# A change to a kernel

A Trainium2 kernel in raw Bass. Each change is traced through the code before it is run; then its result is given, and at the end why.

## The inputs

From the reference program:

~~~python
kernel_name = 'mk_sandwich_d2_jaxref_r8_11ab31'
~~~

The reference program's inputs, by name, type and shape:

~~~text
L0_attn_resid: float32 [1, 1024, 512]
L0_attn_Wq: float32 [512, 512]
L0_attn_Wk: float32 [512, 128]
L0_attn_Wv: float32 [512, 128]
L0_attn_Wo: float32 [512, 512]
L0_ffn_qweight_gu: uint32 [64, 2752]
L0_ffn_qzeros_gu: uint32 [4, 344]
L0_ffn_scales_gu: float32 [4, 2752]
L0_ffn_g_idx_gu: int32 [512]
L0_ffn_qweight_down: uint32 [172, 512]
L0_ffn_qzeros_down: uint32 [10, 64]
L0_ffn_scales_down: float32 [10, 512]
L0_ffn_g_idx_down: int32 [1376]
L1_attn_w_q: float32 [512, 4096]
L1_attn_w_k: float32 [512, 1024]
L1_attn_w_v: float32 [512, 1024]
L1_attn_w_o: float32 [4096, 512]
L1_ffn_W_base: float32 [512, 512]
L1_ffn_b_base: float32 [512]
L1_ffn_W_router: float32 [8, 512]
L1_ffn_lora_A: float32 [8, 16, 512]
L1_ffn_lora_B: float32 [8, 512, 16]
~~~

## The kernel

This version passes the check below. Parts that the changes do not touch are left out, as marked.

~~~python
from contextlib import ExitStack, contextmanager
import concourse.bass as bass
import concourse.mybir as mybir
F32 = mybir.dt.float32
F32R = mybir.dt.float32r
I32 = mybir.dt.int32
U32 = mybir.dt.uint32
ALU = mybir.AluOpType
ACT = mybir.ActivationFunctionType
AX = mybir.AxisListType
P = 128
T = 1024
D = 512
KT = D // P
TB = T // P
HALF = 512
# ... lines 17 to 23 left out
INTER = 1376
NIBBLES = 8
GU_GROUPS = 4
DN_GROUPS = INTER // 128
FT = -(-INTER // P)
# ... lines 29 to 32 left out
class Core:
    def __init__(self, nc, ctx):
        self.nc, self.own = nc, []
        self.banks = [ctx.enter_context(nc.psum_tensor(f"bank{i}", [P, HALF], F32)) for i in range(4)]
        self.slots = [ctx.enter_context(nc.psum_tensor(f"slot{i}", [P, 2 * HALF], F32)) for i in range(2)]
    def sem(self, name):
        handle = self.nc.alloc_semaphore(name=name)
        self.own.append(handle)
        return handle
    @contextmanager
    def stage(self, name):
        before, self.own = self.own, []
# ... lines 45 to 51 left out
    ident, mask, eps, ones = tensors
# ... lines 53 to 65 left out
def seam(core, name, consts, acc, xh, xl, x_src, x_dst, residual, last, ahead=(), on_pool=None):
    nc = core.nc
    ident, mask, eps, ones = consts
    src = x_src.rearrange("(b p) d -> p b d", p=P)
    dst = x_dst.rearrange("(b p) d -> p b d", p=P) if x_dst is not None else None
    with core.stage(name) as sb:
        x_in = sb("x_in", [P, TB, D]) if residual else acc
        xn = sb("xn", [P, TB, D])
        stats = [sb(f"stats{i}", [P, TB, 6]) for i in range(2)]
        mv = [sb(f"mv{i}", [P, TB, 2]) for i in range(2)]
        std = [sb(f"std{i}", [P, TB]) for i in range(2)]
        rstd = [sb(f"rstd{i}", [P, TB]) for i in range(2)]
        shift = sb("shift", [P, TB])
        x_loaded = [core.sem(f"{name}_x_loaded{h}") for h in range(2)]
        stored = core.sem(f"{name}_stored")
# ... lines 81 to 84 left out
        x_new = core.sem(f"{name}_x_new")
        x_new_dve = core.sem(f"{name}_x_new_dve")
        shifted = core.sem(f"{name}_shifted")
        xn_ready = core.sem(f"{name}_xn_ready")
# ... lines 89 to 93 left out
        with nc.Block() as block:
# ... lines 95 to 139 left out
                def statistics(i, h, ready):
                    blocks = range(h * hb, (h + 1) * hb)
                    for b in blocks:
                        ready(b)
                        dve.bn_stats(stats[i][:, b, :], acc[:, b, :]).then_inc(stat, 1)
                    for n, b in enumerate(blocks):
                        dve.wait_ge(stat, count[0] + n + 1)
                        dve.bn_aggr(mv[i][:, b, :], stats[i][:, b, :]).then_inc(stat, 1)
                    count[0] += 2 * hb
                def root(i, h, n):
                    dve.wait_ge(std_ready, n)
                    dve.reciprocal(rstd[i][:, h * hb:(h + 1) * hb], std[i][:, h * hb:(h + 1) * hb]).then_inc(stat, 1)
                    count[0] += 1
                    dve.wait_ge(stat, count[0])
# ... lines 154 to 185 left out
            def _(pe):
                if last:
                    return
                for n in range(2 * KT):
# ... lines 190 to 192 left out
                    for b in range(hb):
                        pe.wait_ge(xn_ready, h * hb + b + 1)
                        t = pe.transpose(core.banks[n % 4][:, b * P:(b + 1) * P], xn[:, h * hb + b, k * P:(k + 1) * P],
                                         ident[:, :])
# ... lines 197 to 208 stand in the diff
        self.std = [small(i, 2) for i in range(2)]
        self.rstd = [small(i, 3) for i in range(2)]
        self.shift = [small(i, 4) for i in range(2)]
        sem = lambda n: core.sem(f"{name}_{n}")
        self.x_loaded = [sem(f"x_loaded{i}") for i in range(self.RING)]
        self.stored = [sem(f"stored{i}") for i in range(self.RING)]
        self.summed = [sem(f"summed{i}") for i in range(2)]
        self.spread = [sem(f"spread{i}") for i in range(2)]
# ... lines 217 to 246 stand in the diff
    def scalar(self, act, s):
# ... lines 248 to 255 stand in the diff
        if 0 <= b < TB:
# ... lines 257 to 269 stand in the diff
        dve.bn_aggr(self.mv[i][:, b, :], self.stats[i][:, b, :]).then_inc(self.spread[i], 1)
# ... lines 271 to 276 stand in the diff
    def vector(self, dve, s):
        last = self.turned_to is None
        if s < TB:
# ... lines 280 to 307 stand in the diff
            pe.wait_ge(self.lo, b - 1)
        for k in range(KT):
# ... lines 310 to 313 left out
        mm = pe.matmul(out, w, m, start=start and n == 0, stop=stop and n == len(pairs) - 1)
# ... lines 315 to 317 left out
class Layer0Weights:
    NW = 2 * D + 3 * P
    SW = D + 2 * P
    def __init__(self, raw, cos, sin, io):
        self.raw, self.cos, self.sin = raw, cos, sin
# ... lines 323 to 332 left out
def project_layer0(core, consts, xh, xl, weights, q_scr, k_scr, v32, k_stack, q_first):
    nc = core.nc
    ident, mask, eps, ones = consts
    raw, cos, sin, NW, SW = weights.raw, weights.cos, weights.sin, weights.NW, weights.SW
    QK = D // P + 1
    with core.stage("p0") as sb:
        wh = sb("wh", [P, KT, NW], F32R)
        wl = sb("wl", [P, KT, NW], F32R)
# ... lines 341 to 346 left out
        w_hi = core.sem("p0_w_hi")
# ... lines 348 to 546 left out
    tiles = [it for it in pe if it[0] == "S"]
# ... lines 548 to 550 left out
    home, after, users, at = [], [], [None] * 4, 0
# ... lines 552 to 565 left out
    ident, mask, eps, ones = consts
    UNITS, RING, PT, QBUFS = 2 * KV, RING0, PT0, 3
# ... lines 568 to 581 left out
        low = [sb(f"low{i}", [P, GH, 4]) for i in range(LEAD0 + 1)]
        mm = [sb(f"mm{i}", [P, P]) for i in range(2)]
# ... lines 584 to 590 left out
        zeros_set = core.sem("a0_zeros_set")
# ... lines 592 to 753 left out
def attention(core, name, layer, consts, acc, xh, xl, io):
    nc = core.nc
    ident, mask, eps, ones = consts
# ... lines 757 to 817 left out
    with core.stage(name) as sb:
# ... lines 819 to 821 left out
        low = sb("low", [P, NB, 4])
# ... lines 823 to 827 left out
        wo_h = sb("wo_h", [P, AJ, D], F32R)
        wo_l = sb("wo_l", [P, AJ, D], F32R)
# ... lines 830 to 841 left out
            k_stack = sb("k_stack", [DQ, KV, T], F32R)
# ... lines 843 to 856 left out
        w_hi = core.sem(f"{name}_w_hi")
# ... lines 858 to 869 left out
        acc_zero = core.sem(f"{name}_acc_zero")
# ... lines 871 to 881 left out
        read = lambda g, n: g * N + (N0 + n + 1 + 2)
# ... lines 883 to 904 left out
        with nc.Block() as block:
# ... lines 906 to 911 left out
                def load(g, what, j):
                    if what == "kv":
                        sp.wait_ge(kv_split, g + (j + 1))
                        for s, w in enumerate((io["wk"], io["wv"])):
                            sp.dma_start(wkv_raw[:, :, s * P:(s + 1) * P],
                                         w.rearrange("(k p) n -> p k n", p=P)[:, :, bass.ds(g * P + j * P, P)]).then_inc(kv_loaded, 16)
                    elif what == "q":
                        sp.wait_ge(q_split, g * GH + (j + 1))
                        sp.dma_start(wq_raw[:, j % 2, :, :], io["wq"].rearrange("(k p) n -> p k n", p=P)
                                     [:, :, bass.ds(g * (GH * P) + j * P, P)]).then_inc(q_loaded[j % 2], 16)
                    else:
                        sp.wait_ge(wo_split, g * GH + (j + 1))
                        sp.dma_start(wo_raw[:, j % 2, :],
                                     io["wo"][bass.ds(g * (GH * P) + j * P, P), :]).then_inc(wo_loaded[j % 2], 16)
# ... lines 926 to 1045 left out
                def high(g, n, count, dst, scale):
                    act.wait_ge(slot_full, full(g, n))
                    act.activation(dst, slot_of(n)[:, :], ACT.Copy, scale=scale).then_inc(hi_done, 1)
# ... lines 1049 to 1200 left out
            def _(pe):
# ... lines 1202 to 1319 left out
                    item(0, place_start, it)
# ... lines 1321 to 1329 stand in the diff
    def spread_rows(src, out, rows, cols):
        sp.dma_start(out, src.unsqueeze(1).to_broadcast([rows // NIBBLES, NIBBLES, cols])).then_inc(sem, 16)
    for k in range(KT):
        for s in range(2):
# ... lines 1334 to 1340 stand in the diff
    with core.stage("s1") as sb:
        at_h, at_l = sb("at_h", [P, KT, T], F32R), sb("at_l", [P, KT, T], F32R)
        at_banks = [core.slots[n // 2][:, n % 2 * HALF:(n % 2 + 1) * HALF] for n in range(4)]
        out_bank = lambda b: core.banks[b % 2]
        hot_gu, zero_gu, hot_dn, sel_gu, sel_dn = (tables[n] for n in ("hot_gu", "zero_gu", "hot_dn", "sel_gu", "sel_dn"))
        shift, raw, nibble = tables["shift"], tables["raw"], tables["nibble"]
# ... lines 1347 to 1357 stand in the diff
        zq_loaded, scale_loaded, raw_loaded = core.sem("s1_zq_loaded"), core.sem("s1_scale_loaded"), core.sem("s1_raw_loaded")
        sel_zero, hots_zero = core.sem("s1_sel_zero"), core.sem("s1_hots_zero")
        id_step, hots_set, hots_turned, hot_copied = (core.sem(f"s1_{n}") for n in ("id_step", "hots_set", "hots_turned", "hot_copied"))
# ... lines 1361 to 1377 stand in the diff
                sp.dma_start(shift[:, :], io["shift"]).then_inc(group_loaded, 16)
# ... lines 1379 to 1381 left out
                sp.dma_start(ids[32 + FT - 1:32 + FT, 0:F_LAST],
                             io["idx_dn"][(FT - 1) * P:INTER].rearrange("(a p) -> a p", a=1)).then_inc(ids_loaded, 16)
# ... lines 1384 to 1392 stand in the diff
                pool.memset(sel_dn[:, :].bitcast(F32), 0.0).then_inc(sel_zero, 1)
                pool.memset(zero_gu[0:64, :].bitcast(F32), 0.0).then_inc(sel_zero, 1)
# ... lines 1395 to 1398 left out
                pool.wait_ge(scale_lo, 1)
# ... lines 1400 to 1407 stand in the diff
                    act.wait_ge(at_turned, n + 1)
                    k, cols = n % KT, slice(n // KT * HALF, (n // KT + 1) * HALF)
                    act.activation(at_h[:, k, cols], at_banks[n % 4], ACT.Copy).then_inc(at_hi, 1)
# ... lines 1411 to 1413 left out
                act.wait_ge(sel_zero, 3)
                act.activation(sel_dn[0:GROUPS, :], scale_dn, ACT.Copy).then_inc(scale_hi, 1)
# ... lines 1416 to 1430 stand in the diff
            def _(dve):
                def low(n):
# ... lines 1433 to 1481 stand in the diff
                    k, h = n % KT, n // KT
                    if n >= 4:
                        pe.wait_ge(at_lo, n - 3)
# ... lines 1485 to 1494 stand in the diff
                project(0)
# ... lines 1496 to 1500 left out
                for b in range(TB):
                    if b < len(HOT_BANKS):
                        if b == 0:
# ... lines 1504 to 1514 stand in the diff
    CHUNKS = 3
    with core.stage("f0") as sb:
        hot_tile = sb("hot_tile", [P, 2, P], F32R)
        hot_gu, zero_gu, hot_dn, sel_gu, sel_dn = (tables[n] for n in ("hot_gu", "zero_gu", "hot_dn", "sel_gu", "sel_dn"))
# ... lines 1519 to 1530 stand in the diff
            "selected",
            "diff_done",
# ... lines 1533 to 1542 left out
        ADDED = 8 + 8 * (FT - 1)
        ahead_loaded = core.sem("f0_ahead_loaded")
        way = Seam(core, "s2", consts, x_src, x_dst, lambda b: acc[:, b, :], lambda eng, b: eng.wait_ge(S["added"], ADDED + b + 1),
                   Seam.tiles(sb), (xh, xl), (core.banks[2], core.banks[3]))
# ... lines 1547 to 1565 left out
        with nc.Block() as block:
            @block.sync
            def _(sp):
# ... lines 1569 to 1578 left out
                way.sync(sp)
                sp.wait_ge(ahead_loaded, 16 * len(ahead))
# ... lines 1581 to 1587 stand in the diff
                    pool.sem_inc(S["own_pool"], 1)
                    pool.tensor_tensor(l, flat(weight[:, (par + c) % 2, :], c, F), h.bitcast(F32),
                                       ALU.subtract).then_inc(S["w_lo"], 1)
                def body(f, par, F, F_next):
                    for h in range(2):
# ... lines 1593 to 1596 left out
                        pool.sem_inc(S["own_pool"], 1)
                        pool.tensor_tensor(hl[0:F, cols], hid[0:F, h, :], hh[0:F, cols].bitcast(F32),
# ... lines 1599 to 1606 stand in the diff
            @block.scalar
# ... lines 1608 to 1614 stand in the diff
                    act.activation(h, flat(weight[:, (par + c) % 2, :], c, F), ACT.Copy).then_inc(S["w_hi"], 1)
                def body(f, par, F, F_next):
                    for h in range(2):
# ... lines 1618 to 1625 left out
                        act.wait_ge(S["dn"], f * 8 + (4 * h + 4))
# ... lines 1627 to 1644 stand in the diff
                        dve.tensor_scalar(nibble[:, par, :], raw[:, par, :], shift[:, 0:1], 15, ALU.logical_shift_right,
                                          ALU.bitwise_and).then_inc(S["unpacked"], 1)
# ... lines 1647 to 1652 left out
                def weights(f, par, c, F):
                    n = (par + c) % 2
                    begin = first_tile(f)
                    dve.wait_ge(S["selected"], f * CHUNKS + (c + 1 + CHUNKS))
                    dve.wait_ge(S["unpacked"], f + (2 if F == P else 3))
                    if not begin or c:
                        dve.wait_ge(S["weight_done"], f * CHUNKS + c)
                    dve.tensor_tensor(flat(diff[:, n, :], c, F), chunk(nibble, par, c, F), flat(zero_bank, c, F),
                                      ALU.subtract).then_inc(S["diff_done"], 1)
                    dve.wait_ge(S["diff_done"], f * CHUNKS + (c + 1))
                    if not begin or c == 2:
                        dve.wait_ge(S["w_lo"], f * CHUNKS + (c - 1))
                    dve.tensor_tensor(flat(weight[:, n, :], c, F), flat(diff[:, n, :], c, F), flat(scale_bank, c, F),
                                      ALU.mult).then_inc(S["weight_done"], 1)
# ... lines 1667 to 1674 left out
                def body(f, par, F, F_next):
                    if F_next:
                        unpack(f + 1, 1 - par, F_next)
                    for h in range(2):
# ... lines 1679 to 1681 left out
                        if h == 0 and not first_tile(f):
                            for b in range(4, 8):
                                add(f - 1, b)
                    if F_next:
# ... lines 1686 to 1701 stand in the diff
                        pe.wait_ge(S["weight_done"], f * CHUNKS + c)
                    if c == 2:
                        pe.wait_ge(S["hot_copied"], f + 1)
                        hot = hot_tile[:, par, 0:F]
                        pe.matmul(zero_bank[0:F, :], hot[64:64 + GD, :], sel_dn[64:64 + GD, :], start=True, stop=True)
                        mm = pe.matmul(scale_bank[0:F, :], hot[0:32 + GD, :], sel_dn[0:32 + GD, :], start=True, stop=True)
                    else:
                        pe.sem_inc(S["own_pe"], 1)
                        for i in range(2):
                            hot = hot_gu[:, (2 * c + i) * P:(2 * c + i + 1) * P]
                            cols = bass.ds(f * P, F)
                            zo, so = (b[:, i * 2 * P:(i + 1) * 2 * P].rearrange("p (s n) -> p s n", s=2)[:, :, 0:F]
                                      for b in (zero_bank, scale_bank))
                            pe.matmul(zo, zero_gu[0:64 + GD, (2 * c + i) * P:(2 * c + i + 1) * P], sel_gu[0:64 + GD, :, cols], start=True, stop=True)
                            mm = pe.matmul(so, hot[0:32 + GD, :], sel_gu[0:32 + GD, :, cols], start=True, stop=True)
                    mm.then_inc(S["selected"], 1)
# ... lines 1718 to 1726 left out
                def body(f, par, F, F_next):
# ... lines 1728 to 1741 left out
                            down(f - 1, 1 - par, 1, P)
# ... lines 1743 to 1750 stand in the diff
                    way.tensor(pe, b)
# ... lines 1752 to 1757 left out
         "before": sb("m_before", [P, EXPERTS, EXPERTS])}
# ... lines 1759 to 1765 left out
def lora_mixture(core, consts, acc, xh, xl, inputs):
    nc = core.nc
    ident, mask, eps, ones = consts
    ER = EXPERTS * RANK
    with core.stage("m") as sb:
        wb, la, wr, lb, bias, before = (inputs[n] for n in ("wb", "la", "wr", "lb", "bias", "before"))
        NW = D + ER + EXPERTS
# ... lines 1773 to 1835 left out
                def step(ins):
                    steps[0] += 1
                    ins.then_inc(r, 1)
                    dve.wait_ge(r, steps[0])
# ... lines 1840 to 1925 left out
def program(nc, io, out):
    with ExitStack() as ctx, ExitStack() as ctx_w:
        core = Core(nc, ctx)
        sb = lambda n, shape, dt=F32: ctx.enter_context(nc.sbuf_tensor(n, shape, dt))
        ident, mask, eps, ones = sb("ident", [P, P]), sb("mask", [P, T]), sb("eps", [P, 1]), sb("ones", [P, P])
        consts = (ident, mask, eps, ones)
        acc = sb("acc", [P, TB, D])
# ... lines 1933 to 1938 stand in the diff
                nc.sbuf_tensor("q_first", [P, 2, GH, HALF], F32R) as q_first:
            with nc.sbuf_tensor("xh0", [P, KT, T], F32R) as xh, nc.sbuf_tensor("xl0", [P, KT, T], F32R) as xl:
                with nc.sbuf_tensor("w0", [P, KT, Layer0Weights.NW], F32) as raw, nc.sbuf_tensor("cos", [P, T], F32) as cos, \
                        nc.sbuf_tensor("sin", [P, T], F32) as sin:
                    weights = Layer0Weights(raw, cos, sin, io)
# ... lines 1944 to 1959 stand in the diff
            ahead = [(wkv_raw[:, :, i * P:(i + 1) * P], io[f"L1_attn_w_{w}"].rearrange("(k p) n -> p k n", p=P)[:, :, 0:P])
# ... lines 1961 to 1999 left out
def kernel(**inputs):
# ... lines 2001 to 2006 left out
    fed = {f"in_{name}": a for name, a in arrays.items()}
    io = {name: nc.dram_tensor(f"in_{name}", a.shape, mybir.dt.from_np(a.dtype), kind="ExternalInput").ap()
# ... lines 2009 to 2013 left out
~~~

## The check

Each version is built for the chip and then run in the instruction-level simulator with its race detector on. The run must end, and the outputs must be finite and agree with the reference within bounds. A version can fail by a data race, a semaphore race, a deadlock, NaN or inf, wrong values, a read of memory that it has not written, or a refusal by the build. The simulator fills memory that was never written with NaN and refuses most reads of bytes that still belong to an earlier tile.

## Change 1, to the kernel above

~~~diff
--- before.py
+++ after.py
@@ -197,12 +197,13 @@
                     t.then_inc(turned, 1)
 class Seam:
     RING = 4
+    STEPS = TB + 3
     def __init__(self, core, name, consts, x_src, x_dst, out, ready, tiles, turned_to=None, turn_banks=None):
         self.ident, _, self.eps, _ = consts
         self.src = x_src.rearrange("(b p) d -> b p d", p=P)
         self.dst = x_dst.rearrange("(b p) d -> b p d", p=P)
         self.out, self.ready, self.turn_banks, self.turned_to = out, ready, turn_banks, turned_to
-        self.x_in, self.x_new, self.xn, self.small = tiles
+        self.x, self.y, self.xn, self.small = tiles
         small = lambda n, i: self.small[:, n * TB * 6 + i * TB:n * TB * 6 + (i + 1) * TB]
         self.stats = [self.small[:, 2 * TB * 6 + i * TB * 6:2 * TB * 6 + (i + 1) * TB * 6].rearrange("p (b s) -> p b s", s=6) for i in range(2)]
         self.mv = [self.small[:, i * TB * 6:i * TB * 6 + 2 * TB].rearrange("p (b s) -> p b s", s=2) for i in range(2)]
@@ -217,30 +218,32 @@
         self.rooted = [sem(f"rooted{i}") for i in range(2)]
         self.inverted = [sem(f"inverted{i}") for i in range(2)]
         self.shifted = [sem(f"shifted{i}") for i in range(2)]
-        self.normed, self.x_ready, self.xn_ready = sem("normed"), sem("x_ready"), sem("xn_ready")
+        self.y_ready, self.x_ready, self.xn_ready = sem("y_ready"), sem("x_ready"), sem("xn_ready")
         self.turned, self.hi, self.lo = sem("turned"), sem("hi"), sem("lo")
     SMALL = 4 * TB * 6
     @staticmethod
     def tiles(sb):
-        return (sb("x_in", [P, Seam.RING, D])[:, :, :], sb("x_new", [P, Seam.RING, D])[:, :, :],
+        return (sb("x", [P, Seam.RING, D])[:, :, :], sb("y", [P, Seam.RING, D])[:, :, :],
                 sb("xn", [P, 2, D])[:, :, :], sb("small", [P, Seam.SMALL])[:, :])
     def load(self, sp, b):
+        r = b % self.RING
         if b >= self.RING:
-            sp.wait_ge(self.x_ready, b - self.RING + 1)
-        sp.dma_start(self.x_in[:, b % self.RING, :], self.src[b]).then_inc(self.x_loaded[b % self.RING], 16)
+            sp.wait_ge(self.stored[r], 16 * (b // self.RING))
+        sp.dma_start(self.x[:, r, :], self.src[b]).then_inc(self.x_loaded[r], 16)
     def sync(self, sp):
         for b in range(TB):
-            if b + self.RING < TB:
-                self.load(sp, b + self.RING)
             sp.wait_ge(self.x_ready, b + 1)
-            sp.dma_start(self.dst[b], self.x_new[:, b % self.RING, :]).then_inc(self.stored[b % self.RING], 16)
+            sp.dma_start(self.dst[b], self.x[:, b % self.RING, :]).then_inc(self.stored[b % self.RING], 16)
+            if b and b - 1 + self.RING < TB:
+                self.load(sp, b - 1 + self.RING)
         for i in range(self.RING):
             sp.wait_ge(self.stored[i], 16 * (TB // self.RING))
     def gpsimd(self, pool, b):
         r = b % self.RING
-        pool.wait_ge(self.x_loaded[r], 16 * (b // self.RING + 1))
-        pool.wait_ge(self.normed, b + 1)
-        pool.tensor_tensor(self.x_new[:, r, :], self.x_new[:, r, :], self.x_in[:, r, :], ALU.add).then_inc(self.x_ready, 1)
+        pool.wait_ge(self.y_ready, b + 1)
+        pool.wait_ge(self.shifted[0], b + 1)
+        pool.tensor_tensor(self.x[:, r, :], self.y[:, r, :], self.shift[0][:, b:b + 1].to_broadcast([P, D]),
+                           ALU.add).then_inc(self.x_ready, 1)
     def root(self, act, i, b):
         act.wait_ge(self.spread[i], b + 1)
         act.activation(self.std[i][:, b:b + 1], self.mv[i][:, b, 1:2], ACT.Sqrt, bias=self.eps[:, 0:1]).then_inc(self.rooted[i], 1)
@@ -248,8 +251,6 @@
         last = self.turned_to is None
         if s < TB:
             self.root(act, 0, s)
-        if not last and 0 <= s - 1 < TB:
-            self.root(act, 1, s - 1)
         if last:
             return
         b = s - 1
@@ -257,13 +258,15 @@
             act.wait_ge(self.shifted[1], b + 1)
             if b >= 2:
                 act.wait_ge(self.turned, b - 1)
-            act.activation(self.xn[:, b % 2, :], self.x_new[:, b % self.RING, :], ACT.Identity, scale=self.rstd[1][:, b:b + 1],
+            act.activation(self.xn[:, b % 2, :], self.y[:, b % self.RING, :], ACT.Identity, scale=self.rstd[1][:, b:b + 1],
                            bias=self.shift[1][:, b:b + 1]).then_inc(self.xn_ready, 1)
         b = s - 2
         if 0 <= b < TB:
             act.wait_ge(self.turned, b + 1)
             act.activation(self.turned_to[0][:, :, b * P:(b + 1) * P], self.turn_banks[b % 2][:, :].rearrange("p (k t) -> p k t", k=KT),
                            ACT.Copy).then_inc(self.hi, 1)
+        if s < TB:
+            self.root(act, 1, s)
     def statistics(self, dve, i, b, x):
         dve.bn_stats(self.stats[i][:, b, :], x).then_inc(self.summed[i], 1)
         dve.wait_ge(self.summed[i], b + 1)
@@ -271,6 +274,7 @@
     def inverse(self, dve, i, b):
         dve.wait_ge(self.rooted[i], b + 1)
         dve.reciprocal(self.rstd[i][:, b:b + 1], self.std[i][:, b:b + 1]).then_inc(self.inverted[i], 1)
+    def shift_of(self, dve, i, b):
         dve.wait_ge(self.inverted[i], b + 1)
         dve.scalar_tensor_tensor(self.shift[i][:, b:b + 1], self.mv[i][:, b, 0:1], -1.0, self.rstd[i][:, b:b + 1],
                                  ALU.mult, ALU.mult).then_inc(self.shifted[i], 1)
@@ -280,28 +284,29 @@
             self.ready(dve, s)
             self.statistics(dve, 0, s, self.out(s))
         if not last and 0 <= s - 1 < TB:
-            dve.wait_ge(self.x_ready, s)
-            self.statistics(dve, 1, s - 1, self.x_new[:, (s - 1) % self.RING, :])
-        if s < TB:
-            dve.wait_ge(self.rooted[0], s + 1)
-            dve.reciprocal(self.rstd[0][:, s:s + 1], self.std[0][:, s:s + 1]).then_inc(self.inverted[0], 1)
-            dve.wait_ge(self.inverted[0], s + 1)
-            if s >= self.RING:
-                dve.wait_ge(self.stored[s % self.RING], 16 * (s // self.RING))
-                if not last:
-                    dve.wait_ge(self.xn_ready, s - self.RING + 1)
-            dve.tensor_scalar(self.x_new[:, s % self.RING, :], self.out(s), self.mv[0][:, s, 0:1], self.rstd[0][:, s:s + 1],
-                              ALU.subtract, ALU.mult).then_inc(self.normed, 1)
-        if last:
-            return
-        if 0 <= s - 1 < TB:
             self.inverse(dve, 1, s - 1)
-        b = s - 2
-        if 0 <= b < TB:
+            self.shift_of(dve, 1, s - 1)
+        b = s - 3
+        if not last and 0 <= b < TB:
             dve.wait_ge(self.hi, b + 1)
             cols = slice(b * P, (b + 1) * P)
             dve.tensor_tensor(self.turned_to[1][:, :, cols], self.turn_banks[b % 2][:, :].rearrange("p (k t) -> p k t", k=KT),
                               self.turned_to[0][:, :, cols].bitcast(F32), ALU.subtract).then_inc(self.lo, 1)
+        if s < TB:
+            r = s % self.RING
+            self.inverse(dve, 0, s)
+            dve.wait_ge(self.x_loaded[r], 16 * (s // self.RING + 1))
+            if s >= self.RING:
+                dve.wait_ge(self.x_ready, s - self.RING + 1)
+                if not last:
+                    dve.wait_ge(self.xn_ready, s - self.RING + 1)
+            dve.wait_ge(self.inverted[0], s + 1)
+            dve.scalar_tensor_tensor(self.y[:, r, :], self.out(s), self.rstd[0][:, s:s + 1], self.x[:, r, :],
+                                     ALU.mult, ALU.add).then_inc(self.y_ready, 1)
+            self.shift_of(dve, 0, s)
+            if not last:
+                dve.wait_ge(self.y_ready, s + 1)
+                self.statistics(dve, 1, s, self.y[:, r, :])
     def tensor(self, pe, b):
         pe.wait_ge(self.xn_ready, b + 1)
         if b >= 2:
@@ -1321,9 +1326,13 @@
                 for u in range(2):
                     unit(0, place_start, True, u)
                 turns(pe, turn)
+ZERO_GU = GU_GROUPS * NIBBLES
+ZERO_ROWS = ZERO_GU + DN_GROUPS * NIBBLES
 def swiglu_tables(sb):
     return {"hot_gu": sb("f0_hot_gu", [P, D], F32R), "zero_gu": sb("f0_zero_gu", [P, D], F32R), "hot_dn": sb("f0_hot_dn", [P, FT * P], F32R),
             "sel_gu": sb("f0_sel_gu", [P, 2, INTER], F32R), "sel_dn": sb("f0_sel_dn", [P, D], F32R),
+            "wh": sb("f0_wh", [P, 2, KT, 2, P], F32R), "wl": sb("f0_wl", [P, 2, KT, 2, P], F32R),
+            "dh": sb("f0_dh", [P, 2, D], F32R), "dl": sb("f0_dl", [P, 2, D], F32R),
             "shift": sb("f0_shift", [P, 1], U32),
             "raw": sb("f0_raw", [P, 2, 3 * HALF], U32), "nibble": sb("f0_nibble", [P, 2, 3 * HALF], U32)}
 def load_nibbles(sp, io, raw, par, f, F, sem):
@@ -1334,7 +1343,7 @@
             spread_rows(io["qgu"][k * 16:(k + 1) * 16, bass.ds(f * P + s * INTER, F)],
                         raw[:, par, (2 * k + s) * P:(2 * k + s) * P + F], P, F)
     spread_rows(io["qdn"][bass.ds(f * (P // NIBBLES), F // NIBBLES), :], raw[0:F, par, 2 * HALF:3 * HALF], F, D)
-def finish_layer0(core, consts, xh, xl, ctxn, wo_h, wo_l, x_src, x_dst, tables, io):
+def finish_layer0(core, consts, xh, xl, ctxn, wo_h, wo_l, x_src, x_dst, tables, io, zeros_scr):
     nc = core.nc
     ident, mask, eps, ones = consts
     GROUPS, TILES = DN_GROUPS, KT + FT
@@ -1347,11 +1356,18 @@
         ids, idf, wrap = sb("ids", [HALF // 8, P], I32), sb("idf", [HALF // 8, P]), sb("wrap", [HALF // 8, P])
         id_of = sb("id_of", [P, TILES])
         group = sb("group", [P, GROUPS])
-        hots = sb("hots", [P, TILES, P])
+        HOT = 80
+        hots = nibble[:, 1, 0:TILES * HOT].bitcast(F32).rearrange("p (t r) -> p t r", r=HOT)
+        spare = raw[:, 1, :].bitcast(F32)
+        x_tile, y_tile = sb("x", [P, Seam.RING, D]), sb("y", [P, Seam.RING, D])
         pack = sb("pack", [P, 2 * INTER + D])
+        diff, weight = pack[:, 0:HALF], pack[:, HALF:3 * HALF].rearrange("p (i n) -> p i n", i=2)
         scale_gu, scale_dn = pack[0:GU_GROUPS, 0:2 * INTER], pack[0:GROUPS, 2 * INTER:2 * INTER + D]
-        bits_gu, bits_dn = pack[64:64 + GU_GROUPS, 0:2 * INTER].bitcast(U32), pack[96:96 + GROUPS, 0:D].bitcast(U32)
-        zq_gu, zq_dn = sb("zq_gu", [P, 2 * INTER // NIBBLES], U32), sb("zq_dn", [P, D // NIBBLES], U32)
+        words, dn_words, per_row = INTER * 2 // NIBBLES // NIBBLES, D // NIBBLES // NIBBLES, INTER // 4
+        zq, bits, zeros = sb("zq", [ZERO_ROWS, words], U32), sb("bits", [ZERO_ROWS, per_row], U32), sb("zeros", [ZERO_ROWS, per_row], F32R)
+        wh, wl, dh, dl = (tables[n] for n in ("wh", "wl", "dh", "dl"))
+        chunk_parts = [(wh[:, 0, 2 * c:2 * c + 2, :, :], wl[:, 0, 2 * c:2 * c + 2, :, :]) for c in range(2)] + [(dh[:, 0, :], dl[:, 0, :])]
+        like = lambda t, c: t if c == 2 else t.rearrange("p (k s n) -> p k s n", k=2, s=2)
         at_turned, at_hi, at_lo = core.sem("s1_at_turned"), core.sem("s1_at_hi"), core.sem("s1_at_lo")
         out_done = core.sem("s1_out_done")
         ids_set, ids_loaded, group_loaded = core.sem("s1_ids_set"), core.sem("s1_ids_loaded"), core.sem("s1_group_loaded")
@@ -1361,17 +1377,21 @@
         ids_turned, id_of_set = core.sem("s1_ids_turned"), core.sem("s1_id_of_set")
         bits_set, zeros_set, scale_hi, scale_lo = (core.sem(f"s1_{n}") for n in ("bits_set", "zeros_set", "scale_hi", "scale_lo"))
         unpacked = core.sem("s1_unpacked")
+        zq_set, zeros_out, zeros_back, acc_zero = (core.sem(f"s1_{n}") for n in ("zq_set", "zeros_out", "zeros_back", "acc_zero"))
+        selected, diff_done, weight_done, w_hi, w_lo = (core.sem(f"s1_{n}") for n in ("selected", "diff_done", "weight_done", "w_hi", "w_lo"))
         way = Seam(core, "s1", consts, x_src, x_dst, lambda b: out_bank(b)[:, :], lambda eng, b: eng.wait_ge(out_done, b + 1),
-                   Seam.tiles(sb), (xh, xl), (core.banks[2], core.banks[3]))
+                   (x_tile[:, :, :], y_tile[:, :, :], spare[:, 0:2 * D].rearrange("p (i d) -> p i d", i=2),
+                    spare[:, 2 * D:2 * D + Seam.SMALL]), (xh, xl), (core.banks[2], core.banks[3]))
         HOT_BANKS = [(t, min(t + 4, TILES)) for t in range(0, TILES, 4)]
-        hot_out = [hot_gu[:, :]] + [hot_dn[:, (t0 - KT) * P:(t1 - KT) * P] for t0, t1 in HOT_BANKS[1:]]
+        hot_out = [hot_gu[0:HOT, :]] + [hot_dn[0:HOT, (t0 - KT) * P:(t1 - KT) * P] for t0, t1 in HOT_BANKS[1:]]
         with nc.Block() as block:
             @block.sync
             def _(sp):
                 for b in range(2):
                     way.load(sp, b)
-                sp.dma_start(zq_gu[64:64 + GU_GROUPS, :], io["qzeros_gu"]).then_inc(zq_loaded, 16)
-                sp.dma_start(zq_dn[96:96 + GROUPS, :], io["qzeros_dn"]).then_inc(zq_loaded, 16)
+                sp.wait_ge(zq_set, 1)
+                sp.dma_start(zq[0:ZERO_GU, :], io["qzeros_gu"].rearrange("g (i c) -> (g i) c", i=NIBBLES)).then_inc(zq_loaded, 16)
+                sp.dma_start(zq[ZERO_GU:ZERO_ROWS, 0:dn_words], io["qzeros_dn"].rearrange("g (i c) -> (g i) c", i=NIBBLES)).then_inc(zq_loaded, 16)
                 sp.dma_start(scale_gu, io["scales_gu"]).then_inc(scale_loaded, 16)
                 sp.dma_start(scale_dn, io["scales_dn"]).then_inc(scale_loaded, 16)
                 sp.dma_start(group[:, :], io["group"]).then_inc(group_loaded, 16)
@@ -1384,9 +1404,18 @@
                 for b in range(2, way.RING):
                     way.load(sp, b)
                 load_nibbles(sp, io, raw, 0, 0, P, raw_loaded)
+                sp.wait_ge(zeros_set, 1)
+                sp.dma_start(zeros_scr, zeros[:, :].bitcast(F32)).then_inc(zeros_out, 16)
+                sp.wait_ge(zeros_out, 16)
+                sp.wait_ge(sel_zero, 3)
+                sp.dma_start(sel_gu[64:64 + GU_GROUPS, :, :].bitcast(F32).rearrange("g s n -> g (s n)"),
+                             zeros_scr[0:ZERO_GU, :].rearrange("(g i) c -> g (i c)", i=NIBBLES)).then_inc(zeros_back, 16)
+                sp.dma_start(sel_dn[64:64 + GROUPS, :].bitcast(F32).rearrange("g (i c) -> g i c", i=NIBBLES),
+                             zeros_scr[ZERO_GU:ZERO_ROWS, 0:D // NIBBLES].rearrange("(g i) c -> g i c", i=NIBBLES)).then_inc(zeros_back, 16)
                 way.sync(sp)
             @block.gpsimd
             def _(pool):
+                pool.memset(zq[:, :], 0).then_inc(zq_set, 1)
                 pool.memset(ids[:, :], 0).then_inc(ids_set, 1)
                 pool.memset(hots[:, :, :], 0.0).then_inc(hots_zero, 1)
                 pool.memset(sel_gu[:, :, :].bitcast(F32), 0.0).then_inc(sel_zero, 1)
@@ -1400,8 +1429,20 @@
                 pool.tensor_tensor(sel_gu[32:32 + GU_GROUPS, :, :].rearrange("g s n -> g (s n)"), scale_gu,
                                    sel_gu[0:GU_GROUPS, :, :].bitcast(F32).rearrange("g s n -> g (s n)"), ALU.subtract).then_inc(scale_lo, 1)
                 pool.wait_ge(scale_lo, 2)
-                for b in range(TB):
+                def low_weight(c):
+                    pool.wait_ge(w_hi, c + 1)
+                    pool.tensor_tensor(chunk_parts[c][1], like(weight[:, c % 2, :], c), chunk_parts[c][0].bitcast(F32),
+                                       ALU.subtract).then_inc(w_lo, 1)
+                for b in range(4):
                     way.gpsimd(pool, b)
+                pool.wait_ge(at_turned, 2 * KT)
+                pool.memset(ctxn[:, :, :], 0.0).then_inc(acc_zero, 1)
+                for b in range(4, TB):
+                    way.gpsimd(pool, b)
+                    if b > 4:
+                        low_weight(b - 5)
+                pool.wait_ge(acc_zero, 1)
+                pool.wait_ge(w_lo, 3)
             @block.scalar
             def _(act):
                 def high(n):
@@ -1416,15 +1457,19 @@
                 for n in range(KT, 2 * KT):
                     high(n)
                 act.activation(sel_gu[0:GU_GROUPS, :, :].rearrange("g s n -> g (s n)"), scale_gu, ACT.Copy).then_inc(scale_hi, 1)
-                for s in range(TB + 2):
+                for s in range(Seam.STEPS):
                     way.scalar(act, s)
-                    if 2 <= s < 2 + len(HOT_BANKS):
-                        i = s - 2
+                    if 1 <= s < 1 + len(HOT_BANKS):
+                        i = s - 1
                         act.wait_ge(hots_turned, i + 1)
                         t0, t1 = HOT_BANKS[i]
-                        act.activation(hot_out[i], at_banks[i][:, 0:(t1 - t0) * P], ACT.Copy).then_inc(hot_copied, 1)
+                        act.activation(hot_out[i], at_banks[i][0:HOT, 0:(t1 - t0) * P], ACT.Copy).then_inc(hot_copied, 1)
                         if i == 0:
-                            act.activation(zero_gu[64:P, :], at_banks[0][64:P, :], ACT.Copy).then_inc(hot_copied, 1)
+                            act.activation(zero_gu[64:HOT, :], at_banks[0][64:HOT, :], ACT.Copy).then_inc(hot_copied, 1)
+                    if s in (6, 7, 8):
+                        c = s - 6
+                        act.wait_ge(weight_done, c + 1)
+                        act.activation(chunk_parts[c][0], like(weight[:, c % 2, :], c), ACT.Copy).then_inc(w_hi, 1)
                 act.wait_ge(hot_copied, len(HOT_BANKS) + 1)
                 act.wait_ge(scale_hi, 2)
             @block.vector
@@ -1433,49 +1478,66 @@
                     dve.wait_ge(at_hi, n + 1)
                     k, cols = n % KT, slice(n // KT * HALF, (n // KT + 1) * HALF)
                     dve.tensor_tensor(at_l[:, k, cols], at_banks[n % 4], at_h[:, k, cols].bitcast(F32), ALU.subtract).then_inc(at_lo, 1)
-                def zero_bits(zq, bits, s0, s1):
-                    v = bits.rearrange("g (c s) -> g c s", s=NIBBLES)
-                    for s in range(s0, s1):
-                        dve.tensor_scalar(v[:, :, s], zq, 4 * s, 15, ALU.logical_shift_right, ALU.bitwise_and).then_inc(bits_set, 1)
+                def unpack_zeros():
+                    dve.wait_ge(zq_loaded, 32)
+                    v = bits[:, :].rearrange("g (c s) -> g c s", s=NIBBLES)
+                    for s in range(NIBBLES):
+                        dve.tensor_scalar(v[:, :, s], zq[:, :], 4 * s, 15, ALU.logical_shift_right, ALU.bitwise_and).then_inc(bits_set, 1)
+                    dve.wait_ge(bits_set, NIBBLES)
+                    dve.tensor_scalar(zeros[:, :], bits[:, :], 1.0, None, ALU.add).then_inc(zeros_set, 1)
                 for n in range(KT):
                     low(n)
-                dve.wait_ge(zq_loaded, 32)
-                zero_bits(zq_gu[64:64 + GU_GROUPS, :], bits_gu, 0, NIBBLES)
+                unpack_zeros()
                 for n in range(KT, 2 * KT):
                     low(n)
-                zero_bits(zq_dn[96:96 + GROUPS, :], bits_dn, 0, NIBBLES)
-                dve.wait_ge(bits_set, 2 * NIBBLES)
-                dve.wait_ge(sel_zero, 3)
-                dve.tensor_scalar(sel_gu[64:64 + GU_GROUPS, :, :].rearrange("g s n -> g (s n)"), bits_gu, 1.0, None, ALU.add).then_inc(zeros_set, 1)
-                dve.tensor_scalar(sel_dn[64:64 + GROUPS, :], bits_dn, 1.0, None, ALU.add).then_inc(zeros_set, 1)
                 steps = [0]
                 def step(make):
                     for rows, g in ((slice(0, 32), GU_GROUPS), (slice(32, 64), GROUPS)):
                         make(rows, float(g)).then_inc(id_step, 1)
                     steps[0] += 2
                     dve.wait_ge(id_step, steps[0])
-                dve.wait_ge(ids_loaded, 48)
-                dve.wait_ge(group_loaded, 32)
-                step(lambda c, g: dve.tensor_copy(idf[c, :], ids[c, :]))
-                step(lambda c, g: dve.tensor_scalar(wrap[c, :], idf[c, :], 0.0, g, ALU.is_lt, ALU.mult))
-                step(lambda c, g: dve.tensor_tensor(idf[c, :], idf[c, :], wrap[c, :], ALU.add))
-                step(lambda c, g: dve.tensor_scalar(wrap[c, :], idf[c, :], 0.0, g - 1, ALU.max, ALU.min))
-                dve.wait_ge(hots_zero, 1)
-                dve.wait_ge(ids_turned, 1)
-                dve.tensor_copy(id_of[:, 0:KT], at_banks[0][:, 0:KT]).then_inc(id_of_set, 1)
-                dve.tensor_copy(id_of[:, KT:TILES], at_banks[0][:, 32:32 + FT]).then_inc(id_of_set, 1)
-                dve.wait_ge(id_of_set, 2)
-                for r in (0, 32, 64):
-                    dve.tensor_tensor(hots[:, :, r:r + GROUPS], id_of[:, :].unsqueeze(2).to_broadcast([P, TILES, GROUPS]),
-                                      group[:, :].unsqueeze(1).to_broadcast([P, TILES, GROUPS]), ALU.is_equal).then_inc(hots_set, 1)
-                for s in range(TB + 2):
+                def group_ids():
+                    dve.wait_ge(ids_loaded, 48)
+                    step(lambda c, g: dve.tensor_copy(idf[c, :], ids[c, :]))
+                    step(lambda c, g: dve.tensor_scalar(wrap[c, :], idf[c, :], 0.0, g, ALU.is_lt, ALU.mult))
+                    step(lambda c, g: dve.tensor_tensor(idf[c, :], idf[c, :], wrap[c, :], ALU.add))
+                    step(lambda c, g: dve.tensor_scalar(wrap[c, :], idf[c, :], 0.0, g - 1, ALU.max, ALU.min))
+                def one_hots():
+                    dve.wait_ge(group_loaded, 32)
+                    dve.wait_ge(hots_zero, 1)
+                    dve.wait_ge(ids_turned, 1)
+                    dve.tensor_copy(id_of[:, 0:KT], at_banks[0][:, 0:KT]).then_inc(id_of_set, 1)
+                    dve.tensor_copy(id_of[:, KT:TILES], at_banks[0][:, 32:32 + FT]).then_inc(id_of_set, 1)
+                    dve.wait_ge(id_of_set, 2)
+                    for r in (0, 32, 64):
+                        dve.tensor_tensor(hots[:, :, r:r + GROUPS], id_of[:, :].unsqueeze(2).to_broadcast([P, TILES, GROUPS]),
+                                          group[:, :].unsqueeze(1).to_broadcast([P, TILES, GROUPS]), ALU.is_equal).then_inc(hots_set, 1)
+                def first_weights(c):
+                    dve.wait_ge(selected, c + 1)
+                    if c == 0:
+                        dve.wait_ge(scale_lo, 2)
+                        dve.wait_ge(unpacked, 1)
+                    else:
+                        dve.wait_ge(weight_done, c)
+                    if c == 2:
+                        dve.wait_ge(w_lo, 1)
+                    dve.tensor_tensor(like(diff, c), like(nibble[:, 0, c * HALF:(c + 1) * HALF], c), like(at_banks[2 * (c % 2)], c),
+                                      ALU.subtract).then_inc(diff_done, 1)
+                    dve.wait_ge(diff_done, c + 1)
+                    dve.tensor_tensor(like(weight[:, c % 2, :], c), like(diff, c), like(at_banks[2 * (c % 2) + 1], c),
+                                      ALU.mult).then_inc(weight_done, 1)
+                group_ids()
+                for s in range(Seam.STEPS):
                     way.vector(dve, s)
-                    if s == TB - 1:
+                    if s == 0:
+                        one_hots()
+                    if s == 3:
                         dve.wait_ge(raw_loaded, 9 * 16)
                         dve.tensor_scalar(nibble[:, 0, :], raw[:, 0, :], shift[:, 0:1], 15, ALU.logical_shift_right,
                                           ALU.bitwise_and).then_inc(unpacked, 1)
-                dve.wait_ge(zeros_set, 2)
-                dve.wait_ge(unpacked, 1)
+                    if s in (5, 6, 7):
+                        first_weights(s - 5)
+                dve.wait_ge(weight_done, 3)
             @block.tensor
             def _(pe):
                 for n in range(2 * KT):
@@ -1485,10 +1547,26 @@
                     for b in range(4):
                         t = pe.transpose(at_banks[n % 4][:, b * P:(b + 1) * P], ctxn[:, 4 * h + b, k * P:(k + 1) * P], ident[:, :])
                     t.then_inc(at_turned, 1)
+                def select_first(c):
+                    zero, scale = at_banks[2 * (c % 2)], at_banks[2 * (c % 2) + 1]
+                    pe.wait_ge(hot_copied, len(HOT_BANKS) + 1)
+                    pe.wait_ge(zeros_back, 32)
+                    pe.wait_ge(scale_lo, 2)
+                    if c == 2:
+                        pe.wait_ge(weight_done, 1)
+                        pe.matmul(zero, hot_dn[64:64 + GROUPS, 0:P], sel_dn[64:64 + GROUPS, :], start=True, stop=True)
+                        mm = pe.matmul(scale, hot_dn[0:32 + GROUPS, 0:P], sel_dn[0:32 + GROUPS, :], start=True, stop=True)
+                    else:
+                        for i in range(2):
+                            k = 2 * c + i
+                            zo, so = (t[:, i * 2 * P:(i + 1) * 2 * P].rearrange("p (s n) -> p s n", s=2) for t in (zero, scale))
+                            pe.matmul(zo, zero_gu[0:64 + GROUPS, k * P:(k + 1) * P], sel_gu[0:64 + GROUPS, :, 0:P], start=True, stop=True)
+                            mm = pe.matmul(so, hot_gu[0:32 + GROUPS, k * P:(k + 1) * P], sel_gu[0:32 + GROUPS, :, 0:P], start=True, stop=True)
+                    mm.then_inc(selected, 1)
                 def project(b):
                     pe.wait_ge(at_lo, 4 * (b // 4 + 1))
                     if b >= 2:
-                        pe.wait_ge(way.normed, b - 1)
+                        pe.wait_ge(way.y_ready, b - 1)
                     toks = slice(b * P, (b + 1) * P)
                     products(pe, out_bank(b)[:, :], [pr for k in range(KT) for pr in three(
                         at_h[:, k, toks], at_l[:, k, toks], wo_h[:, k, :], wo_l[:, k, :])]).then_inc(out_done, 1)
@@ -1504,11 +1582,13 @@
                             pe.wait_ge(hots_set, 3)
                         t0, t1 = HOT_BANKS[b]
                         for t in range(t0, t1):
-                            mm = pe.transpose(at_banks[b][:, (t - t0) * P:(t - t0 + 1) * P], hots[:, t, :], ident[:, :])
+                            mm = pe.transpose(at_banks[b][0:HOT, (t - t0) * P:(t - t0 + 1) * P], hots[:, t, :], ident[:, :])
                         mm.then_inc(hots_turned, 1)
                     way.tensor(pe, b)
                     if b + 3 < TB:
                         project(b + 3)
+                    if b in (3, 4, 5):
+                        select_first(b - 3)
 def swiglu(core, consts, acc, xh, xl, tables, io, x_src, x_dst, ahead):
     nc = core.nc
     G, GD, WIDE = GU_GROUPS, DN_GROUPS, 2 * INTER
@@ -1519,12 +1599,10 @@
         shift, raw, nibble = tables["shift"], tables["raw"], tables["nibble"]
         diff = sb("diff", [P, 2, HALF])
         weight = sb("weight", [P, 2, HALF])
-        wh, wl = sb("wh", [P, 2, KT, 2, P], F32R), sb("wl", [P, 2, KT, 2, P], F32R)
-        dh, dl = sb("dh", [P, 2, D], F32R), sb("dl", [P, 2, D], F32R)
+        wh, wl, dh, dl = (tables[n] for n in ("wh", "wl", "dh", "dl"))
         gate, hid = sb("gate", [P, 2, HALF]), sb("hid", [P, 2, HALF])
         hh, hl = sb("hh", [P, T], F32R), sb("hl", [P, T], F32R)
         S = {n: core.sem(f"f0_{n}") for n in (
-            "acc_zero",
             "raw_loaded0", "raw_loaded1",
             "unpacked",
             "hot_copied",
@@ -1581,7 +1659,7 @@
             @block.gpsimd
             def _(pool):
                 pool.sem_inc(S["h_lo"], 2)
-                pool.memset(acc[:, :, :], 0.0).then_inc(S["acc_zero"], 1)
+                pool.sem_inc(S["w_lo"], CHUNKS)
                 def low(f, par, c, F):
                     h, l = parts(par, c, F)
                     pool.wait_ge(S["w_hi"], f * CHUNKS + (c + 1))
@@ -1599,8 +1677,6 @@
                                            ALU.subtract).then_inc(S["h_lo"], 1)
                     if F_next:
                         low(f + 1, 1 - par, 2, F_next)
-                for c in range(CHUNKS):
-                    low(0, 0, c, P)
                 turns(pool, body)
                 for b in range(TB):
                     way.gpsimd(pool, b)
@@ -1608,7 +1684,7 @@
             def _(act):
                 def hot(f, par, F):
                     act.wait_ge(S["selected"], f * CHUNKS)
-                    act.activation(hot_tile[:, par, 0:F], hot_dn[:, bass.ds(f * P, F)].bitcast(F32), ACT.Copy).then_inc(S["hot_copied"], 1)
+                    act.activation(hot_tile[0:80, par, 0:F], hot_dn[0:80, bass.ds(f * P, F)].bitcast(F32), ACT.Copy).then_inc(S["hot_copied"], 1)
                 def high(f, par, c, F):
                     h, l = parts(par, c, F)
                     act.wait_ge(S["weight_done"], f * CHUNKS + (c + 1))
@@ -1627,18 +1703,18 @@
                         act.activation(hh[0:F, cols], hid[0:F, h, :], ACT.Copy).then_inc(S["h_hi"], 1)
                     if F_next:
                         high(f + 1, 1 - par, 2, F_next)
-                act.activation(hot_tile[:, 0, :], hot_dn[:, 0:P].bitcast(F32), ACT.Copy).then_inc(S["hot_copied"], 1)
-                for c in range(CHUNKS):
-                    high(0, 0, c, P)
+                act.sem_inc(S["hot_copied"], 1)
+                act.sem_inc(S["w_hi"], CHUNKS)
                 turns(act, body)
-                for s in range(TB + 2):
+                for s in range(Seam.STEPS):
                     way.scalar(act, s)
             @block.vector
             def _(dve):
                 dve.sem_inc(S["unpacked"], 2)
                 dve.sem_inc(S["hid"], 2)
                 dve.sem_inc(S["added"], 8)
-                dve.wait_ge(S["acc_zero"], 1)
+                dve.sem_inc(S["diff_done"], CHUNKS)
+                dve.sem_inc(S["weight_done"], CHUNKS)
                 def unpack(f, par, F):
                     dve.wait_ge(S[f"raw_loaded{par}"], (f + 2 - par) * (LOADS // 2))
                     if F == P:
@@ -1686,16 +1762,14 @@
                         weights(f + 1, 1 - par, 2, F_next)
                     for b in range(4):
                         add(f, b)
-                for c in range(CHUNKS):
-                    weights(0, 0, c, P)
                 turns(dve, body)
-                for s in range(TB + 2):
+                for s in range(Seam.STEPS):
                     if TB // 2 <= s < TB:
                         add(FT - 1, s)
                     way.vector(dve, s)
             @block.tensor
             def _(pe):
-                pe.sem_inc(S["selected"], CHUNKS)
+                pe.sem_inc(S["selected"], 2 * CHUNKS)
                 pe.sem_inc(S["dn"], 8)
                 def select(f, par, c, F):
                     if c or not first_tile(f):
@@ -1743,8 +1817,6 @@
                     if F_next:
                         select(f + 1, 1 - par, 2, F_next)
                     down(f, par, 0, F)
-                for c in range(CHUNKS):
-                    select(0, 0, c, P)
                 turns(pe, body)
                 down(FT - 1, 0, 1, F_LAST)
                 for b in range(TB):
@@ -1933,6 +2005,7 @@
         x_scr = [nc.dram_tensor(f"x_after_{i}", (T, D), F32).ap() for i in range(3)]
         q_scr = nc.dram_tensor("q_parts", (2, D, T), F32).ap()
         k_scr = nc.dram_tensor("k_parts", (2, P, T), F32).ap()
+        zeros_scr = nc.dram_tensor("zeros", (ZERO_ROWS, INTER // 4), F32).ap()
         constants(core, consts, io["ident"], io["mask"])
         resid = io["L0_attn_resid"].rearrange("b t d -> (b t) d")
         with nc.sbuf_tensor("v32", [P, TB, KV, 2 * DH0], F32) as v32, nc.sbuf_tensor("k_stack", [P, KV, T], F32R) as k_stack, \
@@ -1944,16 +2017,15 @@
                     seam(core, "s0", consts, acc, xh, xl, resid, None, False, False, weights.loads, weights.swap)
                     project_layer0(core, consts, xh, xl, weights, q_scr, k_scr, v32, k_stack, q_first)
             right = ctx_w.enter_context
-            ctxn = right(nc.sbuf_tensor("ctxn", [P, TB, D], F32, side="right"))
             wo_h, wo_l = (right(nc.sbuf_tensor(n, [P, KT, D], F32R, side="right")) for n in ("wo_h", "wo_l"))
-            attention0(core, consts, v32, k_stack, q_first, q_scr, io["L0_attn_Wo"], wo_h, wo_l, ctxn)
+            attention0(core, consts, v32, k_stack, q_first, q_scr, io["L0_attn_Wo"], wo_h, wo_l, acc)
         xh, xl = sb("xh", [P, KT, T], F32R), sb("xl", [P, KT, T], F32R)
         with ExitStack() as ctx_f:
             tables = swiglu_tables(lambda n, shape, dt=F32: ctx_f.enter_context(nc.sbuf_tensor(n, shape, dt)))
             fed = {"qgu": io["L0_ffn_qweight_gu"], "qdn": io["L0_ffn_qweight_down"], "qzeros_gu": io["L0_ffn_qzeros_gu"],
                    "qzeros_dn": io["L0_ffn_qzeros_down"], "scales_gu": io["L0_ffn_scales_gu"], "scales_dn": io["L0_ffn_scales_down"],
                    "idx_gu": io["L0_ffn_g_idx_gu"], "idx_dn": io["L0_ffn_g_idx_down"], "group": io["group"], "shift": io["shift"]}
-            finish_layer0(core, consts, xh, xl, ctxn, wo_h, wo_l, resid, x_scr[0], tables, fed)
+            finish_layer0(core, consts, xh, xl, acc, wo_h, wo_l, resid, x_scr[0], tables, fed, zeros_scr)
             ctx_w.close()
             wq_raw = right(nc.sbuf_tensor("wq_raw", [P, 2, KT, P], F32, side="right"))
             wkv_raw = right(nc.sbuf_tensor("wkv_raw", [P, KT, 2 * P], F32, side="right"))
~~~

### Trace

1. Hunks in order.
   - `Seam`: buffers `x`, `y`, `xn`, `small`. `normed` becomes `y_ready`, and a load now waits on `stored`. Pool adds the shift in place, `root(1, s)` moves to the end of the scalar step, the lo pass moves to step b+3, and `STEPS` is 11.
   - `swiglu_tables`: gains `wh`, `wl`, `dh`, `dl`.
   - `finish_layer0`: `hots` lies over `nibble[:, 1]`, and `xn` and `small` over `raw[:, 1]`. `diff` and `weight` lie over `pack`. Zeros pass through `zeros_scr`. Tile 0's select, weights and hi/lo split run here, and `ctxn` is cleared.
   - `swiglu`: the tile-0 prologue is replaced by `sem_inc`s, and `acc_zero` goes.
   - `program`: `zeros_scr` is added, and `acc` replaces `ctxn`.

2. Arithmetic of `Seam`. `y = out*rstd0 + x`, and Pool makes `x = y + shift0` with shift0 = -mean*rstd0, so the stored value is the old one. Does the second norm change when it is taken on `y`? shift0 is constant along D for each token, so variance and centred values are the same. Values hold.

3. Slot reuse. At s=4, r=0, DVE waits `x_ready` ≥ 1 (Pool has read y[0]), `xn_ready` ≥ 1 (ScalarE has read it) and `x_loaded[0]` ≥ 32. Its own bn_stats of y[0] was closed by the `summed[1]` wait. Load 4 waits `stored[0]` ≥ 16, and load 7 waits `stored[3]` ≥ 16 after store 4. Pool's in-place write follows `y_ready`, which DVE raises after reading x. On the DVE queue, the y op waits `inverted[0]`, the shift op waits `inverted`, and the second statistics wait `y_ready`. None leans on issue order.

4. Does the small layout overlap? `small = lambda n, i`, so `small(i, 2)` is i*48+16: mv 0–15, std 16–23, rstd 24–31, shift 32–39, then +48, with stats at 96–191. In `spare`, xn takes 1024 and small 192, so 1216 of 1536. Disjoint.

5. Cycle hunt in the seam. DVE step s needs `rooted[0]` from the start of ScalarE step s, and ScalarE's last item needs `spread[1]` from the end of DVE step s. ScalarE step s, b=s-1, needs `shifted[1]` ≥ s, made in DVE step s before its y work from `root(1, s-1)` of the previous step. DVE's lo for b=s-3 needs `hi` ≥ s-2, raised in ScalarE step s-1. PE `tensor(b)` needs lo b-1, from DVE step b+1, and `project(b+3)` needs `y_ready` ≥ b+2, also step b+1. Step 10 performs lo for b=7. It runs through.

6. `one_hots` now follows `way.vector(0)`. DVE step 0 needs only project(0) and ScalarE's root. `group_ids` comes before it, so PE's id transpose can be fed. The order in lines 1496–1500 is left out, but even project(2) placed first needs only `y_ready` 1, from step 0, and the `at_lo` 4 that project(0) has already waited for. PE b=0 waits `hots_set` 3, and ScalarE copies bank i at s=i+1, after PE b=i. `hot_copied` reaches 5 after ScalarE step 4.

7. Tile 0. PE b=3: tensor(3) needs ScalarE step 4, project(6) needs y(4), and select_first(0) needs `hot_copied` 5. None of these needs a later PE item.
   - DVE step 5: first_weights(0) needs `selected` 1.
   - PE b=4: tensor(4), project(7), select_first(1) into banks 2 and 3.
   - PE b=5: tensor(5) needs ScalarE step 6; select_first(2) needs `weight_done` 1 before it rewrites banks 0 and 1.
   - DVE step 7: first_weights(2) needs `w_lo` 1. Pool gives it at b=5 after `w_hi` 1, at the end of ScalarE step 6, which needs DVE step 6 only.
   - ScalarE step 8 takes `weight_done` 3, and Pool b=7 takes `w_hi` 3.
   
   No ring of waits closes.

8. Buffers of step 7. `diff` and `weight` cover columns 0–1535 of `pack`, over `scale_gu`, which Pool still reads. `dve.wait_ge(scale_lo, 2)` covers that read. ScalarE's read feeds Pool's subtraction, whose wait is in left-out lines. `diff` is reused after `weight_done` c, and weight slot 0 after `w_lo` 1, which follows `w_hi` 1. The nibbles come from step 3 through `unpacked`, and `shift` through `group_loaded` 32. Chunks 0 and 2 use PSUM banks 0/1 and chunk 1 uses banks 2/3; DVE reads each pair behind `selected`, and PE rewrites banks 0/1 behind `weight_done` 1.

9. Zeros. `words` = 2752/64 = 43, `per_row` = 344, `ZERO_ROWS` = 32+80 = 112. Row g*8+i, word c, nibble s is column i*344+8c+s of group g; `(g i) c -> g (i c)` restores 2752 columns. Down: 8 words become 64 columns, times 8 is 512. Is `zq[32:, 8:43]` written? Pool's memset is, and `zq_set` orders it before the DMAs. DVE waits all of `zq_loaded` 32. SP waits `zeros_out` 16 before reading the scratch, as the Trainium skill's DMA page demands for one DMA reading another's output. It waits `sel_zero` 3 before writing rows 64 up, and PE waits the full `zeros_back` 32. The SBUF sides step partitions in dim 0 only.

10. One-hots. TILES*HOT = 15*80 = 1200 ≤ 1536, and the whole view is memset before the comparisons. Rows used: 0–41 and 64–73, inside 80. `zero_gu` 0–63 comes from memset and 64–79 from ScalarE. `sel_gu` rows 68–73 are memset. The transposes write 80 partitions of a bank from a [128, 80] input, and every later copy reads `0:HOT`. No unwritten row is read by the printed matmuls or by `hot_tile[0:80]`.

11. `acc` as `ctxn`: Pool clears it after `at_turned` 8, when every transpose reading it has completed, and waits `acc_zero` at its end. That replaces the removed DVE wait. s0's use of `acc` is over before attention0 writes it.

12. Swiglu counts at f=0, weights for tile 1, c=0.
    - PE waits `weight_done` 3 (init 3), then raises `selected` 6→7; DVE waits 3+1+3 = 7.
    - `unpacked`: 2+1 = 3, wait 3. `diff_done` reaches 4, wait 4.
    - `high` waits `weight_done` 4; `low` waits `w_hi` 4.
    - `hot_copied` init 1, and c=2 waits 2.
    - Hot tile par 0 at f=2 waits `selected` 6, but tile 0 no longer reads it.
    
    Increments of `own_pool` and `own_pe` shrink by the removed calls. No printed line waits on them; further lines are left out.

13. Space in finish. Constants and acc are 21508. xh/xl are 32768. Tables are 22784+24576+24576+4 = 71940. Stage: 32768+1536+100+16384+13056+2924 = 66768. Right-side wo is 16384. Total 209368 bytes, under about 212800, with small padding; the old set came to 212428. Swiglu only moves the same buffers from stage to tables.

14. Legality. Pool's add reads SBUF only, with a step-0 broadcast. The y operation has one PSUM operand. F32R tiles written through `bitcast(F32)` by DMAs from scratch DRAM also occur in the kernel before the change, in `load_stack`.

15. Forecast: no fault found. The riskiest access is weight slot 0 and banks 0/1 being rewritten for chunk 2, closed by `dve.wait_ge(w_lo, 1)` and `pe.wait_ge(weight_done, 1)`. The residue is in left-out users of `Seam` and of the own counters. A pass is expected.

Verdict before the run: it passes the check (chance of passing: 80 in 100).

### Result

The version passed the check. It also gave the right result on a Trainium2 chip.

## Why change 1 passed

A near version read memory that it had not written, or went out of bounds:

~~~text
RuntimeError: Attempt to read data for sbuf tensor f0_hot_dn (id: 65) accessed memory that's potentially conflicting with
  - k_stack (line 2011, 
~~~

From that version to this one:

~~~diff
--- before.py
+++ after.py
@@ -1685,5 +1685,5 @@
                 def hot(f, par, F):
                     act.wait_ge(S["selected"], f * CHUNKS)
-                    act.activation(hot_tile[:, par, 0:F], hot_dn[:, bass.ds(f * P, F)].bitcast(F32), ACT.Copy).then_inc(S["hot_copied"], 1)
+                    act.activation(hot_tile[0:80, par, 0:F], hot_dn[0:80, bass.ds(f * P, F)].bitcast(F32), ACT.Copy).then_inc(S["hot_copied"], 1)
                 def high(f, par, c, F):
                     h, l = parts(par, c, F)
~~~

The easiest place to break is the shrink of the one-hot tables from 128 rows to `HOT = 80`. `hot_out` now fills only `hot_dn[0:HOT, ...]`, so rows 80 to 127 of `f0_hot_dn` have no printed writer.

The near version still read `hot_dn[:, bass.ds(f * P, F)]` on all 128 partitions. Its message names `f0_hot_dn` and bytes potentially conflicting with `k_stack`, whose scope closed before the tables were allocated. The only line that differs is the copy into `hot_tile`, now `hot_tile[0:80, par, 0:F]` from `hot_dn[0:80, ...]`.

Eighty rows suffice. The comparisons write columns 0–9, 32–41 and 64–73 of each tile of `hots`, which the transposes turn into rows, and its memset covers the rest of the 80. The matmuls read `hot[64:64 + GD, :]` and `hot[0:32 + GD, :]`, so rows 64–73 and 0–41. `zero_gu` gets rows 0–63 from the memset and 64–79 from ScalarE.

The rule is the check's: no read, with few exceptions, of bytes unwritten under their present name. The old kernel kept it because `hots` had 128 columns per tile and the copies wrote every row. In the near version the extra rows would reach only `hot_tile` rows that no printed matmul reads, so chip harm is unlikely (not run).

The trace in hindsight. The forecast was right. Step 10 decided it, reaching rows 0–41 and 64–73 and naming `hot_tile[0:80]`, though step 15 called another access the riskiest.

Steps 1 and 3: Pool's add is not in place. It reads `self.y` and `self.shift[0]` and writes over `self.x`, which DVE has already read; the ordering given in step 3 holds.

Step 6: "needs only project(0) and ScalarE's root" is false. DVE step 0 also waits `x_loaded[0]` 16, from a load that SP issues before any printed wait, so no cycle results.

Step 7: "needs DVE step 6 only" is false. ScalarE step 6 also waits `turned` 5, from PE `tensor(4)`. No cycle results.

Step 10: "every later copy reads `0:HOT`" is false. The `zero_gu` copy reads `at_banks[0][64:HOT, :]`, which is still inside the written rows.

The space sum recounts to 209368 bytes. The pass settles the doubts of steps 8, 12 and 15 over the unprinted `scale_hi` wait, the own counters and left-out users, for the simulator; the chip run gave the right result.

To carry over. When a change narrows the rows written to a table, check that every reader, also in a later stage, is narrowed too, and that the matmul operands stay within the rows still written.
